# A change to a kernel

A Trainium2 kernel in raw Bass. Each change is traced through the code before it is run; then its result is given, and at the end why.

## The inputs

From the reference program:

~~~python
kernel_name = 'mk_adaln_d1_jaxref_r8_4039b0'
~~~

The reference program's inputs, by name, type and shape:

~~~text
L0_attn_x: float32 [8, 1024, 128]
L0_attn_qkv_w: float32 [128, 384]
L0_attn_qkv_b: float32 [384]
L0_attn_out_w: float32 [128, 128]
L0_attn_out_b: float32 [128]
L0_attn_proj: float32 [16, 8, 64]
L0_ffn_gate_w: float32 [8, 128]
L0_ffn_gate_b: float32 [8]
L0_ffn_expert_bias: float32 [8]
L0_ffn_w1: float32 [8, 128, 512]
L0_ffn_b1: float32 [8, 512]
L0_ffn_w2: float32 [8, 512, 128]
L0_ffn_b2: float32 [8, 128]
L0_c: float32 [8, 128]
L0_wmod: float32 [128, 768]
~~~

## The kernel

This version passes the check below. Parts that the changes do not touch are left out, as marked.

~~~python
from contextlib import ExitStack
import concourse.bass as bass
from concourse import mybir
P = 128
BATCH, SEQ, E = 8, 1024, 128
HEADS, HD, FEAT = 16, 8, 64
EXPERTS, DFF = 8, 512
TOKENS = BATCH * SEQ
TILES = TOKENS // P
UNROLL = 4
GROUPS = TILES // UNROLL
PER_BATCH = SEQ // P
PAIRS = HEADS // 2
HW = HD + 1
VW = 224
FW = 96
SW = 96
REGION = TOKENS + P
RW = 400
COL_X, COL_G, COL_ID = E, 2 * E, 3 * E
FTILES = TILES + EXPERTS
FUNROLL = 4
NOWHERE = 16384.0
EPS_LN, EPS_NORM = 1e-5, 1e-6
BIG = 3.0e38
F32 = mybir.dt.float32
BF16 = mybir.dt.bfloat16
I32 = mybir.dt.int32
U32 = mybir.dt.uint32
ALU = mybir.AluOpType
ACT = mybir.ActivationFunctionType
AX = mybir.AxisListType
def wait(eng, sem, value):
    if isinstance(value, int) and value <= 0:
        return
    eng.wait_ge(sem, value)
def adaln_block(nc, x, qkv_w, qkv_b, out_w, out_b, proj, gate_w, gate_b, expert_bias, w1, b1, w2, b2, c, wmod, out):
    ctx = ExitStack()
    with ctx:
        def sb(name, shape, dt=F32):
            return ctx.enter_context(nc.sbuf_tensor(name, shape, dt))
        def pb(name, shape):
            return ctx.enter_context(nc.psum_tensor(name, shape, F32))
        def sem(name):
            return ctx.enter_context(nc.semaphore(name))
        dispatch = nc.dram_tensor("dispatch", [EXPERTS * REGION, RW], F32).ap()
# ... lines 47 to 56 left out
        before = sb("before", [P, EXPERTS, EXPERTS])
        token_no = sb("token_no", [P, TILES])
        row_no = sb("row_no", [P, 1])
        eps_ln = sb("eps_ln", [P, 1])
# ... lines 61 to 91 left out
        x_in = [sb(f"x_in{k}", [P, E]) for k in range(4)]
        stats1, mv1, std1, xn1 = sb("stats1", [P, 6]), sb("mv1", [P, 2]), sb("std1", [P, 2]), sb("xn1", [P, 2, E])
# ... lines 94 to 96 left out
        q_blk = [sb(f"q_blk{k}", [P, PAIRS, 2, P]) for k in range(2)]
        kfT = sb("kfT", [P, PAIRS, P])
# ... lines 99 to 114 left out
        n_t, t_begin, t_end, t_off = (sb(n, [P, EXPERTS]) for n in ("n_t", "t_begin", "t_end", "t_off"))
        ee = sb("ee", [P, EXPERTS, EXPERTS])
        sel_a, sel_b, sel = (q_blk[0][:, :, :, :].rearrange("p j h t -> p (j h t)")[:, k * 640:k * 640 + FTILES * EXPERTS]
                             .rearrange("p (j e) -> p j e", e=EXPERTS) for k in range(3))
        valid, rows_f, exps_f, nowhere = (sb(n, [P, FTILES]) for n in ("valid", "rows_f", "exps_f", "nowhere"))
        rows_a, rows_b = sb("rows_a", [P, FTILES]), sb("rows_b", [P, FTILES])
        rows_i, exps_i = sb("rows_i", [P, FTILES], I32), sb("exps_i", [P, FTILES], I32)
        pad_at = sb("pad_at", [P, EXPERTS], U32)
        xt = [sb(f"xt{k}", [P, RW]) for k in range(4)]
        xtT = sb("xtT", [P, 2, P])
        hid, hidT = (scoresT[:, 8 * w:8 * w + 8, :].rearrange("p (k c) t -> p k (c t)", k=2) for w in range(2))
        y1, y2 = sb("y1", [P, 2, E]), sb("y2", [P, 2, E])
        res = [sb(f"res{k}", [P, E]) for k in range(4)]
        res_i = [sb(f"res_i{k}", [P, 1], U32) for k in range(4)]
        ring = pb("ring", [P, 4, 512])
        o_ps = pb("o_ps", [P, 512])
        f_ps = pb("f_ps", [P, 2, 512])
        m_ps = pb("m_ps", [P, 512])
        s = {n: sem(n) for n in (
            "waited", "weights_in", "ffn_weights_in", "pool_consts", "dve_setup", "pe_setup", "act_setup", "pool_setup",
            "x_in0", "x_in1", "x_in2", "x_in3", "ln1_steps", "std1_done", "xT_ready", "hT_done", "qkv_ready",
            "qk_done", "v_done", "s_ready", "s_masked", "q_ready", "q_lo_done", "q_hi_done", "k_ready", "k_done",
            "kf_ready", "kf_done", "o_ready", "o_copied", "f_ready", "state_steps", "oT_ready", "norm_steps",
            "onT_ready", "onT_done", "proj_ready", "ln2_steps", "std2_done", "xg_done", "h_steps", "payload_done",
            "h2T_ready", "h2T_done", "gate_ready", "gate_steps", "rank_ready", "rank_steps",
            "scat0", "scat1", "scat2", "scat3", "pads_out", "table_steps",
            "xt0", "xt1", "xt2", "xt3", "xtT_ready", "xtT_done", "hid_ready", "hid_done", "hidT_ready",
            "hidT_done", "y_ready", "y_steps", "res_done", "res_i_done", "out0", "out1", "out2", "out3")}
        x_loaded = [s[f"x_in{k}"] for k in range(4)]
        scattered = [s[f"scat{k}"] for k in range(4)]
        xt_loaded = [s[f"xt{k}"] for k in range(4)]
        stored = [s[f"out{k}"] for k in range(4)]
        N_W = 11 + HEADS
        N_FFN_LOADS = 3 + EXPERTS
        SETUP_SILU, SETUP_CT, SETUP_ROWS = 34, 36, 48
        SETUP_TABLES = SETUP_ROWS + 2 + 2 * BATCH
        SETUP_DONE = SETUP_TABLES + 1
        PADS_KNOWN, TABLES_DONE = 1, 22
        x_t = x.rearrange("b (n p) e -> (b n) p e", p=P).rearrange("t p e -> (t p) e")
        out_rows = out.rearrange("b s e -> (b s) e")
        def steps(engine, body, first, last):
            lo, hi = 1, GROUPS - 1
            for n in range(first, lo * UNROLL):
                body(n, n // UNROLL, n % UNROLL, lambda k, n=n: 0 <= n + k < TILES)
            with engine.Fori(lo, hi) as i:
                for u in range(UNROLL):
                    body(i * UNROLL + u, i, u, lambda k: True)
            for n in range(hi * UNROLL, last + 1):
                body(n, n // UNROLL, n % UNROLL, lambda k, n=n: 0 <= n + k < TILES)
        def ffn_steps(engine, body):
            last = FTILES // FUNROLL - 1
            for m in range(-2, FUNROLL):
                body(m, m // 4, m % 4, lambda k, m=m: 0 <= m + k < FTILES)
            with engine.Fori(1, last) as i:
                for u in range(FUNROLL):
                    body(i * FUNROLL + u, i, u, lambda k: True)
            for m in range(last * FUNROLL, FTILES + 1):
                body(m, m // 4, m % 4, lambda k, m=m: 0 <= m + k < FTILES)
        def y_ps(k):
            return o_ps[:, 0:E] if k == 0 else f_ps[:, 0, 0:E]
        def settled(eng):
            eng.sem_inc(s["waited"], 1)
        FIRST, LAST = -3, TILES + 2
        block = ctx.enter_context(nc.Block())
        @block.sync
        def _(sp):
            def load(dst, src, signal):
                sp.dma_start(dst, src).then_inc(s[signal], 16)
            load(c_sb[:, :], c, "weights_in")
            load(wmod_sb[:, :], wmod, "weights_in")
            load(wqkv_sb[:, :], qkv_w, "weights_in")
            load(wo_sb[:, :], out_w, "weights_in")
            load(gw_nat[:, :], gate_w, "weights_in")
            load(vb_row[:, :], qkv_b[2 * E:3 * E][None, :].to_broadcast([P, E]), "weights_in")
            load(ob_row[:, :], out_b[None, :].to_broadcast([P, E]), "weights_in")
            load(gb_row[:, :], gate_b[None, :].to_broadcast([P, EXPERTS]), "weights_in")
            load(eb_row[:, :], expert_bias[None, :].to_broadcast([P, EXPERTS]), "weights_in")
            with nc.allow_non_contiguous_dma(reason="bias columns"):
                load(qb_col[:, :], qkv_b[0:E][:, None], "weights_in")
                load(kb_col[:, :], qkv_b[E:2 * E][:, None], "weights_in")
            for t in range(4):
                sp.dma_start(x_in[t][:, :], x_t[t * P:(t + 1) * P, :]).then_inc(x_loaded[t], 16)
            sp.wait_ge(s["pool_consts"], 2)
            for h in range(HEADS):
                load(proj_bd[h * HD:(h + 1) * HD, h * FEAT:(h + 1) * FEAT], proj[h, :, :], "weights_in")
            load(w1_sb[:, :, :], w1.rearrange("e d f -> d e f"), "ffn_weights_in")
            for e in range(EXPERTS):
                load(w2_sb[:, e, :].rearrange("p (c d) -> p c d", c=DFF // P),
                     w2[e, :, :].rearrange("(c p) d -> p c d", p=P), "ffn_weights_in")
            load(b1_row[:, :, :], b1.rearrange("e f -> (e f)")[None, :].to_broadcast([P, EXPERTS * DFF])
                 .rearrange("p (e f) -> p e f", e=EXPERTS), "ffn_weights_in")
            load(b2_row[:, :, :], b2.rearrange("e f -> (e f)")[None, :].to_broadcast([P, EXPERTS * E])
                 .rearrange("p (e f) -> p e f", e=EXPERTS), "ffn_weights_in")
            with sp.Fori(1, GROUPS) as i:
                for u in range(4):
                    t = i * 4 + u
                    sp.wait_ge(s["ln1_steps"], (t - 4) * 4 + 4)
                    settled(sp)
                    sp.wait_ge(s["xg_done"], t - 3)
                    settled(sp)
                    sp.dma_start(x_in[u][:, :], x_t[bass.ds(t * P, P), :]).then_inc(x_loaded[u], 16)
            sp.wait_ge(s["table_steps"], TABLES_DONE)
            for k in range(4):
                sp.wait_ge(scattered[k], 16 * GROUPS)
            sp.wait_ge(s["pads_out"], 16 * EXPERTS)
            def load_rows(j, u):
                settled(sp)
                at = sp.value_load(rows_i[0:1, bass.ds(j, 1)], min_val=0, max_val=EXPERTS * REGION - P)
                sp.dma_start(xt[u][:, :], dispatch[bass.ds(at, P), :]).then_inc(xt_loaded[u], 16)
            for u in range(4):
                load_rows(u, u)
            with sp.Fori(1, FTILES // 4) as i:
                for u in range(4):
                    sp.wait_ge(s["res_done"], (i - 1) * 4 + u + 1)
                    settled(sp)
                    sp.wait_ge(s["res_i_done"], (i - 1) * 4 + u + 1)
                    load_rows(i * 4 + u, u)
        @block.gpsimd
        def _(pool):
            g = nc.gpsimd
            g.memset(proj_bd[:, 0:512], 0.0).then_inc(s["pool_consts"], 1)
            g.memset(proj_bd[:, 512:1024], 0.0).then_inc(s["pool_consts"], 1)
            g.memset(ident[:, :], 0.0).then_inc(s["pool_consts"], 1)
            g.memset(causal[:, :], 1.0).then_inc(s["pool_consts"], 1)
            g.memset(earlier[:, :], 1.0).then_inc(s["pool_consts"], 1)
            g.memset(batch_sel[:, :, :], 0.0).then_inc(s["pool_consts"], 1)
            g.memset(before[:, :, :], 1.0).then_inc(s["pool_consts"], 1)
            g.memset(ones[:, :], 1.0).then_inc(s["pool_consts"], 1)
            pool.wait_ge(s["pool_consts"], 8)
            g.affine_select(out=ident[:, :], in_=ident[:, :], compare_op=ALU.not_equal, fill=1.0, base=0,
                            pattern=[[-1, P]], channel_multiplier=1).then_inc(s["pool_consts"], 1)
# ... lines 246 to 251 left out
            g.affine_select(out=before[:, :, :], in_=before[:, :, :], compare_op=ALU.is_gt, fill=0.0, base=0,
                            pattern=[[1, EXPERTS], [-1, EXPERTS]], channel_multiplier=0).then_inc(s["pool_consts"], 1)
            g.iota(iota_i[:, 0:FTILES], pattern=[[1, FTILES]], base=0, channel_multiplier=0).then_inc(s["pool_consts"], 1)
            g.iota(iota_i[:, 80:88], pattern=[[-1, EXPERTS]], base=EXPERTS, channel_multiplier=0).then_inc(s["pool_consts"], 1)
            g.iota(iota_i[:, 88:96], pattern=[[REGION, EXPERTS]], base=0, channel_multiplier=0).then_inc(s["pool_consts"], 1)
            g.iota(iota_i[:, 96:97], pattern=[[1, 1]], base=0, channel_multiplier=1).then_inc(s["pool_consts"], 1)
            g.iota(iota_i[:, 128:128 + TILES], pattern=[[P, TILES]], base=0, channel_multiplier=1).then_inc(s["pool_consts"], 1)
            pool.wait_ge(s["dve_setup"], SETUP_TABLES)
            g.tensor_tensor(ob_g[:, :, :], mod_bc[:, :, 0, :], ob_row[:, None, :].to_broadcast([P, GROUPS, E]),
                            ALU.mult).then_inc(s["pool_setup"], 1)
            pool.wait_ge(s["pool_setup"], 1)
            def step(n, gr, u, exists):
                def grp(k):
                    return gr + (u + k) // 4
                if exists(1):
                    t, k = n + 1, (u + 1) % 4
                    pool.wait_ge(x_loaded[k], 16 * (grp(1) + 1))
                    wait(pool, s["ln2_steps"], 5 * (n - 3) + 1)
                    settled(pool)
                    g.tensor_tensor(xg[:, k, :], x_in[k][:, :], ob_g[:, grp(1), :], ALU.add).then_inc(s["xg_done"], 1)
                if exists(-1):
                    t, k = n - 1, (u - 1) % 4
                    wait(pool, scattered[k], 16 * grp(-1))
                    settled(pool)
                    g.tensor_copy(stage[k][:, COL_G:COL_G + E], mod_bc[:, grp(-1), 3, :]).then_inc(s["payload_done"], 1)
                    g.tensor_copy(stage[k][:, COL_ID:COL_ID + 1], token_no[:, bass.ds(t, 1)]).then_inc(s["payload_done"], 1)
                    wait(pool, s["h_steps"], 2 * t)
                    pool.wait_ge(s["ln2_steps"], 5 * t + 5)
                    settled(pool)
                    g.tensor_tensor(h_tmp[:, :], xn2[:, :], mod_bc[:, grp(-1), 2, :], ALU.mult).then_inc(s["h_steps"], 1)
                    pool.wait_ge(s["h_steps"], 2 * t + 1)
                    settled(pool)
                    g.tensor_tensor(stage[k][:, 0:E], h_tmp[:, :], mod_bc[:, grp(-1), 1, :],
                                    ALU.add).then_inc(s["h_steps"], 1)
                if exists(-3):
                    t, k = n - 3, (u - 3) % 4
                    pool.wait_ge(s["rank_steps"], 4 * t + 4)
                    pool.wait_ge(s["h_steps"], 2 * t + 2)
                    pool.wait_ge(s["payload_done"], 2 * t + 2)
                    pool.wait_ge(s["ln2_steps"], 5 * t + 1)
                    settled(pool)
                    g.indirect_dma_start(out=dispatch[:, :], out_offset=bass.IndirectOffsetOnAxis(ap=slot_i[k][:, 0:1], axis=0),
                                         in_=stage[k][:, :], in_offset=None).then_inc(scattered[k], 16)
            steps(pool, step, FIRST, LAST)
            pool.wait_ge(s["table_steps"], PADS_KNOWN)
            for e in range(EXPERTS):
                g.indirect_dma_start(out=dispatch[:, :], out_offset=bass.IndirectOffsetOnAxis(ap=pad_at[:, e:e + 1], axis=0),
                                     in_=pad_rows[:, :], in_offset=None).then_inc(s["pads_out"], 16)
            def finish(j, u, i):
                wait(pool, stored[u], 16 * i)
                pool.wait_ge(s["y_steps"], 3 * j + 3)
                g.tensor_tensor(res[u][:, :], y2[:, u % 2, :], xt[u][:, COL_X:COL_X + E], ALU.add).then_inc(s["res_done"], 1)
                pool.wait_ge(s["res_done"], j + 1)
                settled(pool)
                g.indirect_dma_start(out=out_rows, out_offset=bass.IndirectOffsetOnAxis(ap=res_i[u][:, 0:1], axis=0),
                                     in_=res[u][:, :], in_offset=None, bounds_check=TOKENS - 1,
                                     oob_is_err=False).then_inc(stored[u], 16)
            for u in range(4):
                finish(u, u, 0)
            with pool.Fori(1, FTILES // 4) as i:
                for u in range(4):
                    finish(i * 4 + u, u, i)
            for u in range(4):
                pool.wait_ge(stored[u], 16 * (FTILES // 4))
        @block.scalar
        def _(act):
            a = nc.scalar
            act.wait_ge(s["weights_in"], 16 * N_W)
            a.activation(c_tmp[:, 0, :], c_sb[:, :], ACT.Exp, scale=-1.0).then_inc(s["act_setup"], 1)
            def step(n, gr, u, exists):
                def grp(k):
                    return gr + (u + k) // 4
                if exists(2):
                    t = n + 2
                    act.wait_ge(s["xT_ready"], t + 1)
                    wait(act, s["qkv_ready"], t)
                    b2_ = grp(2)
                    settled(act)
                    a.activation(hT[:, :], m_ps[:, 0:P], ACT.Identity, scale=caT_g(b2_),
                                 bias=saT_g(b2_)).then_inc(s["hT_done"], 1)
                    act.wait_ge(s["qkv_ready"], t + 1)
                    wait(act, s["kf_ready"], 2 * (n + 2 - 2) + 2)
                    a.activation(qkT[:, u % 2, 0, :], m_ps[:, 0:P], ACT.Identity, bias=qb_col[:, 0:1]).then_inc(s["qk_done"], 1)
                    a.activation(qkT[:, u % 2, 1, :], m_ps[:, P:2 * P], ACT.Identity, bias=kb_col[:, 0:1]).then_inc(s["qk_done"], 1)
                base = 2 * (u + 1)
                if exists(1):
                    t, par = n + 1, (u + 1) % 2
                    wait(act, s["o_ready"], n + 1 - 1)
                    for h in range(2):
                        act.wait_ge(s["q_ready"], 2 * t + h + 1)
                        a.activation(q_blk[par][0:64, 4 * h:4 * h + 4, 0, :],
                                     ring[0:64, (base + 4 + h) % 4, :].rearrange("p (j t) -> p j t", j=4),
                                     ACT.Relu).then_inc(s["q_lo_done"], 1)
                if exists(-1):
                    act.wait_ge(s["onT_ready"], n)
                    wait(act, s["proj_ready"], n - 1)
                    a.activation(onT[:, :], m_ps[:, 0:P], ACT.Copy).then_inc(s["onT_done"], 1)
                if exists(1):
                    t = n + 1
                    wait(act, s["s_ready"], 4 * n + 4)
                    for h in range(2):
                        act.wait_ge(s["k_ready"], 2 * t + h + 1)
                        a.activation(kfT[:, 4 * h:4 * h + 4, :],
                                     ring[:, (base + 6 + h) % 4, :].rearrange("p (j t) -> p j t", j=4),
                                     ACT.Relu).then_inc(s["k_done"], 1)
                if exists(-1):
                    act.wait_ge(s["ln2_steps"], 5 * (n - 1) + 3)
                    a.activation(std2[:, 0:1], mv2[:, 1:2], ACT.Sqrt, bias=eps_ln[:, 0:1]).then_inc(s["std2_done"], 1)
                if exists(-2):
                    act.wait_ge(s["h2T_ready"], n - 1)
                    wait(act, s["gate_ready"], n - 2)
                    a.activation(h2T[:, :], m_ps[:, 0:P], ACT.Copy).then_inc(s["h2T_done"], 1)
                if exists(1):
                    t, par = n + 1, (u + 1) % 2
                    wait(act, s["f_ready"], n + 1 - 1)
                    for h in range(2):
                        act.wait_ge(s["kf_ready"], 2 * t + h + 1)
                        a.activation(kf[par][:, 512 * h:512 * h + 512], ring[:, (base + 8 + h) % 4, :],
                                     ACT.Relu).then_inc(s["kf_done"], 1)
                if exists(3):
                    act.wait_ge(s["ln1_steps"], 4 * (n + 3) + 2)
                    a.activation(std1[:, 0:1], mv1[:, 1:2], ACT.Sqrt, bias=eps_ln[:, 0:1]).then_inc(s["std1_done"], 1)
            def caT_g(i):
                return caT[:, :, :].rearrange("p b k -> p (b k)")[:, bass.ds(i, 1)]
            def saT_g(i):
                return saT[:, :, :].rearrange("p b k -> p (b k)")[:, bass.ds(i, 1)]
            act.wait_ge(s["dve_setup"], SETUP_DONE)
            steps(act, step, FIRST, LAST)
            def ffn(m, gr, u, exists):
                if exists(2):
                    act.wait_ge(s["xtT_ready"], m + 3)
                    wait(act, s["hid_ready"], m + 1)
                    a.activation(xtT[:, u % 2, :], m_ps[:, 0:P], ACT.Copy).then_inc(s["xtT_done"], 1)
                if exists(0):
                    act.wait_ge(s["hidT_ready"], m + 1)
                    wait(act, s["y_ready"], m - 1)
                    a.activation(hidT[:, u % 2, :], ring[:, 2 + u % 2, :], ACT.Relu).then_inc(s["hidT_done"], 1)
            ffn_steps(act, ffn)
        @block.vector
        def _(dve):
            v = nc.vector
            count = [0]
            def setup(ins, chained=True):
                count[0] += 1
                ins.then_inc(s["dve_setup"], 1)
                if chained:
                    dve.wait_ge(s["dve_setup"], count[0])
# ... lines 399 to 457 left out
            def step(n, gr, u, exists):
                def grp(k):
                    return gr + (u + k) // 4
                base = 2 * (u + 1)
                def mask(k):
                    dve.wait_ge(s["s_ready"], 4 * n + k + 1)
                    v.tensor_tensor(scoresT[:, 4 * k:4 * k + 4, :],
                                    ring[:, (base + k) % 4, :].rearrange("p (j t) -> p j t", j=4),
                                    causal[:, None, :].to_broadcast([P, 4, P]), ALU.mult).then_inc(s["s_masked"], 1)
                if exists(0):
                    wait(dve, s["o_ready"], n)
# ... lines 469 to 472 left out
                    k = (u + 2) % 4
                    dve.wait_ge(s["qk_done"], 2 * t + 2)
                    wait(dve, s["f_ready"], n - 1)
                    v.tensor_tensor(vaug[k][:, 0:HEADS * HW].rearrange("p (h d) -> p h d", h=HEADS)[:, :, 0:HD],
                                    m_ps[:, 2 * P:3 * P].rearrange("p (h d) -> p h d", h=HEADS),
                                    vb_row[:, :].rearrange("p (h d) -> p h d", h=HEADS), ALU.add).then_inc(s["v_done"], 1)
                if exists(0):
                    mask(2)
                    mask(3)
                if exists(-1):
                    t = n - 1
                    sums = m_ps[:, :].rearrange("p (h k) -> p h k", h=HEADS)
                    dve.wait_ge(s["oT_ready"], t + 1)
                    wait(dve, s["onT_ready"], n - 1)
                    v.tensor_scalar(den[:, 0, :], sums[:, :, HD], EPS_NORM, None, ALU.add).then_inc(s["norm_steps"], 1)
                    dve.wait_ge(s["norm_steps"], 3 * t + 1)
                    v.reciprocal(den[:, 1, :], den[:, 0, :]).then_inc(s["norm_steps"], 1)
                    dve.wait_ge(s["norm_steps"], 3 * t + 2)
                    v.tensor_tensor(o_n[:, :, :], sums[:, :, 0:HD], den[:, 1, :][:, :, None].to_broadcast([P, HEADS, HD]),
                                    ALU.mult).then_inc(s["norm_steps"], 1)
                if exists(1):
                    t, par = n + 1, (u + 1) % 2
# ... lines 495 to 500 left out
                if exists(-1):
                    t, k = n - 1, (u - 1) % 4
                    dve.wait_ge(s["proj_ready"], t + 1)
                    dve.wait_ge(s["xg_done"], t + 1)
                    wait(dve, scattered[k], 16 * grp(-1))
                    x1 = stage[k][:, COL_X:COL_X + E]
                    v.tensor_tensor(x1, m_ps[:, P:2 * P], xg[:, k, :], ALU.add).then_inc(s["ln2_steps"], 1)
                    dve.wait_ge(s["ln2_steps"], 5 * t + 1)
                    v.bn_stats(stats2[:, :], x1).then_inc(s["ln2_steps"], 1)
                    dve.wait_ge(s["ln2_steps"], 5 * t + 2)
                    settled(dve)
                    v.bn_aggr(mv2[:, :], stats2[:, :]).then_inc(s["ln2_steps"], 1)
                if exists(0):
                    dve.wait_ge(s["o_ready"], n + 1)
                    wait(dve, s["oT_ready"], n - 1)
                    v.tensor_copy(o_sb[u % 2][:, :], o_ps[:, :]).then_inc(s["o_copied"], 1)
                if exists(-1):
                    dve.wait_ge(s["std2_done"], n)
                    v.reciprocal(std2[:, 1:2], std2[:, 0:1]).then_inc(s["ln2_steps"], 1)
                    dve.wait_ge(s["ln2_steps"], 5 * (n - 1) + 4)
                    wait(dve, s["h_steps"], 2 * (n - 2) + 1)
                    v.tensor_scalar(xn2[:, :], stage[(u - 1) % 4][:, COL_X:COL_X + E], mv2[:, 0:1], std2[:, 1:2],
                                    ALU.subtract, ALU.mult).then_inc(s["ln2_steps"], 1)
                if exists(-3):
                    t, k = n - 3, (u - 3) % 4
# ... lines 526 to 533 left out
                    v.tensor_tensor_reduce(out=pos_m[:, :], in0=pos[:, :], in1=onehot[:, :], scale=1.0, scalar=0.0,
                                           op0=ALU.mult, op1=ALU.add, accum_out=slot[:, 0:1]).then_inc(s["rank_steps"], 1)
                    dve.wait_ge(s["rank_steps"], 4 * t + 3)
                    wait(dve, scattered[k], 16 * grp(-3))
                    v.tensor_copy(slot_i[k][:, :], slot[:, :]).then_inc(s["rank_steps"], 1)
                if exists(-2):
# ... lines 540 to 545 left out
                    v.scalar_tensor_tensor(out=score[:, :], in0=logits[:, :], scalar=top[:, 0:1], in1=expert_rank[:, :],
                                           op0=ALU.is_equal, op1=ALU.mult).then_inc(s["gate_steps"], 1)
                    dve.wait_ge(s["gate_steps"], 5 * t + 3)
                    v.reduce_max(best[:, :], score[:, :], AX.X).then_inc(s["gate_steps"], 1)
                    dve.wait_ge(s["gate_steps"], 5 * t + 4)
                    v.tensor_scalar(onehot[:, :], expert_rank[:, :], best[:, 0:1], None, ALU.is_equal).then_inc(s["gate_steps"], 1)
                if exists(0):
# ... lines 553 to 557 left out
                        r = slice(64 * half, 64 * half + 64)
                        v.tensor_tensor(new[r, 0:PAIRS * HW].rearrange("p (b j c) -> p b j c", b=2, j=4),
                                        f_ps[r, :, 0:4 * FW].rearrange("p b (j c) -> p b j c", j=4)[:, :, :, HW * half:HW * half + HW],
                                        old[r, 0:PAIRS * HW].rearrange("p (b j c) -> p b j c", b=2, j=4),
                                        ALU.add).then_inc(s["state_steps"], 1)
                    if u == 3:
                        dve.wait_ge(s["state_steps"], done + 2)
                        v.tensor_scalar(new[:, 0:PAIRS * HW], new[:, 0:PAIRS * HW], lim_hi[:, bass.ds(gr + 1, 1)],
                                        lim_lo[:, bass.ds(gr + 1, 1)], ALU.min, ALU.max).then_inc(s["state_steps"], 1)
                if exists(3):
                    t, k, par = n + 3, (u + 3) % 4, (u + 3) % 2
                    dve.wait_ge(x_loaded[k], 16 * (grp(3) + 1))
                    v.bn_stats(stats1[:, :], x_in[k][:, :]).then_inc(s["ln1_steps"], 1)
                    dve.wait_ge(s["ln1_steps"], 4 * t + 1)
                    settled(dve)
                    v.bn_aggr(mv1[:, :], stats1[:, :]).then_inc(s["ln1_steps"], 1)
                    dve.wait_ge(s["std1_done"], t + 1)
                    v.reciprocal(std1[:, 1:2], std1[:, 0:1]).then_inc(s["ln1_steps"], 1)
                    dve.wait_ge(s["ln1_steps"], 4 * t + 3)
                    wait(dve, s["xT_ready"], n + 3 - 1)
                    v.tensor_scalar(xn1[:, par, :], x_in[k][:, :], mv1[:, 0:1], std1[:, 1:2],
                                    ALU.subtract, ALU.mult).then_inc(s["ln1_steps"], 1)
            steps(dve, step, FIRST, LAST)
            n_table = [0]
            def table(ins):
                n_table[0] += 1
                ins.then_inc(s["table_steps"], 1)
                dve.wait_ge(s["table_steps"], n_table[0])
            dve.wait_ge(s["rank_steps"], 4 * TILES)
            table(v.tensor_scalar(pad_at[:, :], filled[:, :], row_no[:, 0:1], None, ALU.add))
            assert n_table[0] == PADS_KNOWN
            table(v.tensor_tensor(n_f[:, :], filled[:, :], region_at[:, :], ALU.subtract))
            table(v.tensor_scalar(n_i[:, :], n_f[:, :], float(P - 1), None, ALU.add))
            table(v.tensor_scalar(n_s[:, :], n_i[:, :], 7, None, ALU.logical_shift_right))
# ... lines 592 to 598 left out
            def over(a):
                return a[:, None, :].to_broadcast([P, FTILES, EXPERTS])
# ... lines 601 to 615 left out
            def ffn(m, gr, u, exists):
                if exists(1):
                    e = dve.value_load(exps_i[0:1, bass.ds(m + 1, 1)], min_val=0, max_val=EXPERTS - 1)
                    k = (u + 1) % 2
                    dve.wait_ge(s["hid_ready"], m + 2)
                    wait(dve, s["hidT_ready"], m)
                    v.tensor_tensor(hid[:, k, :], ring[:, k, :], b1_row[:, e, :], ALU.add).then_inc(s["hid_done"], 1)
                if exists(-1):
                    j = m - 1
                    k4 = (u - 1) % 4
                    k = k4 % 2
                    e = dve.value_load(exps_i[0:1, bass.ds(j, 1)], min_val=0, max_val=EXPERTS - 1)
                    i4 = gr + (u - 1) // 4
                    wait(dve, stored[k4], 16 * i4)
                    v.tensor_scalar(res_i[k4][:, :], xt[k4][:, COL_ID:COL_ID + 1], nowhere[:, bass.ds(j, 1)], None,
                                    ALU.add).then_inc(s["res_i_done"], 1)
                    dve.wait_ge(s["y_ready"], j + 1)
                    wait(dve, s["res_done"], j - 1)
                    v.tensor_tensor(y1[:, k, :], y_ps(k), b2_row[:, e, :], ALU.add).then_inc(s["y_steps"], 1)
                    dve.wait_ge(s["y_steps"], 3 * j + 1)
                    dve.wait_ge(s["res_i_done"], j + 1)
                    v.tensor_tensor(y2[:, k, :], y1[:, k, :], xt[k4][:, COL_G:COL_G + E], ALU.mult).then_inc(s["y_steps"], 2)
            dve.wait_ge(s["ffn_weights_in"], 16 * N_FFN_LOADS)
            ffn_steps(dve, ffn)
        @block.tensor
        def _(pe):
            mm = nc.tensor.matmul
            def tp(dst, src, n_part=P):
                return nc.tensor.transpose(dst, src, ident[0:n_part, 0:n_part])
            pe.wait_ge(s["pool_consts"], 18)
            pe.wait_ge(s["dve_setup"], SETUP_SILU)
            tp(m_ps[:, 0:BATCH], c_sb[:, :], BATCH).then_inc(s["pe_setup"], 1)
            tp(m_ps[:, 8:8 + EXPERTS], gw_nat[:, :], EXPERTS).then_inc(s["pe_setup"], 1)
            pe.wait_ge(s["dve_setup"], SETUP_CT)
            for k in range(2):
                mm(ring[0:BATCH, k, 0:384], cT[:, :], wmod_sb[:, 384 * k:384 * k + 384], start=True, stop=True).then_inc(s["pe_setup"], 1)
            pe.wait_ge(s["dve_setup"], SETUP_ROWS)
            tp(m_ps[:, 16:24], mod_rows[:, 4, :], BATCH)
            tp(m_ps[:, 24:32], mod_rows[:, 5, :], BATCH).then_inc(s["pe_setup"], 1)
            for b in range(BATCH):
                if b >= 4:
# ... lines 657 to 659 left out
            USES = [("xT", 2, [("hT_done", 1, 1)]),
# ... lines 661 to 667 left out
            def small_bank_free(use, n, exists):
                at = [name for name, _, _ in USES].index(use)
                back = 0
                while True:
# ... lines 672 to 677 left out
                    if exists(off - back):
# ... lines 679 to 682 left out
                        return
            def step(n, gr, u, exists):
                def grp(k):
                    return gr + (u + k) // 4
                base = 2 * (u + 1)
                if exists(2):
                    t, par = n + 2, u % 2
                    small_bank_free("xT", n, exists)
                    pe.wait_ge(s["ln1_steps"], 4 * t + 4)
                    tp(m_ps[:, 0:P], xn1[:, par, :]).then_inc(s["xT_ready"], 1)
                def scores(k):
                    if k < 2:
                        pe.wait_ge(s["k_done"], 2 * n + k + 1)
                    else:
                        pe.wait_ge(s["kf_done"], 2 * n + k - 1)
                    for j in (2 * k, 2 * k + 1):
                        last = mm(ring[:, (base + k) % 4, 256 * (j % 2):256 * (j % 2) + 256], kfT[:, j, :],
                                  q_blk[u % 2][:, j, :, :], start=True, stop=True)
                    last.then_inc(s["s_ready"], 1)
# ... lines 702 to 722 left out
                def features(signal, k, pos, src):
                    for j in range(4 * k, 4 * k + 4):
                        last = mm(ring[:, (base + pos) % 4, P * (j % 4):P * (j % 4) + P], proj_bd[:, P * j:P * j + P],
                                  qkT[:, (u + 1) % 2, src, :], start=True, stop=True)
                    last.then_inc(s[signal], 1)
# ... lines 728 to 733 left out
                if exists(-1):
                    pe.wait_ge(s["norm_steps"], 3 * (n - 1) + 3)
                    tp(m_ps[:, 0:P], o_n[:, :, :].rearrange("p h d -> p (h d)")).then_inc(s["onT_ready"], 1)
                if exists(1):
                    for k in range(2):
                        wait(pe, s["s_masked"], 4 * n + k + 3)
                        features("k_ready", k, 6 + k, 1)
                if exists(-1):
                    pe.wait_ge(s["onT_done"], n)
                    mm(m_ps[:, P:2 * P], onT[:, :], wo_g[:, grp(-1), :], start=True, stop=True).then_inc(s["proj_ready"], 1)
                if exists(0):
                    wait(pe, s["o_copied"], n)
                    wait(pe, s["state_steps"], 9 * gr + 2 * u)
                    pe.wait_ge(s["v_done"], n + 1)
                    pe.wait_ge(s["s_masked"], 4 * n + 4)
# ... lines 749 to 761 left out
                if exists(-2):
                    small_bank_free("h2T", n, exists)
                    pe.wait_ge(s["h_steps"], 2 * (n - 2) + 2)
                    tp(m_ps[:, 0:P], stage[(u - 2) % 4][:, 0:E]).then_inc(s["h2T_ready"], 1)
                if exists(1):
                    t = n + 1
# ... lines 768 to 783 left out
                if exists(0):
                    wait(pe, s["state_steps"], 9 * gr + 2 * u)
                    pe.wait_ge(s["kf_done"], 2 * n + 2)
                    for j in range(PAIRS):
                        last = mm(f_ps[:, j // 4, FW * (j % 4):FW * (j % 4) + FW], kf[u % 2][:, P * j:P * j + P],
                                  vaug[u % 4][:, 2 * HW * j:2 * HW * j + FW], start=True, stop=True)
                    last.then_inc(s["f_ready"], 1)
            steps(pe, step, FIRST, LAST)
            def ffn(m, gr, u, exists):
                if exists(2):
                    wait(pe, s["xtT_done"], m + 2)
                    pe.wait_ge(xt_loaded[(u + 2) % 4], 16 * (gr + (u + 2) // 4 + 1))
                    tp(m_ps[:, 0:P], xt[(u + 2) % 4][:, 0:E]).then_inc(s["xtT_ready"], 1)
                if exists(1):
                    e = pe.value_load(exps_i[0:1, bass.ds(m + 1, 1)], min_val=0, max_val=EXPERTS - 1)
                    k = (u + 1) % 2
                    pe.wait_ge(s["xtT_done"], m + 2)
                    wait(pe, s["hid_done"], m)
                    mm(ring[:, k, :], xtT[:, k, :], w1_sb[:, e, :], start=True, stop=True).then_inc(s["hid_ready"], 1)
                if exists(0):
                    pe.wait_ge(s["hid_done"], m + 1)
                    wait(pe, s["hidT_done"], m - 1)
                    for q in range(4):
                        last = tp(ring[:, 2 + u % 2, q * P:(q + 1) * P], hid[:, u % 2, q * P:(q + 1) * P])
                    last.then_inc(s["hidT_ready"], 1)
                if exists(-1):
                    k = (u - 1) % 2
                    e = pe.value_load(exps_i[0:1, bass.ds(m - 1, 1)], min_val=0, max_val=EXPERTS - 1)
                    pe.wait_ge(s["hidT_done"], m)
                    wait(pe, s["y_steps"], 3 * (m - 3) + 1)
                    for q in range(4):
                        last = mm(y_ps(k), hidT[:, k, q * P:(q + 1) * P], w2_sb[:, e, q * E:(q + 1) * E],
                                  start=(q == 0), stop=(q == 3))
                    last.then_inc(s["y_ready"], 1)
            pe.wait_ge(s["table_steps"], TABLES_DONE)
            pe.wait_ge(s["ffn_weights_in"], 16 * N_FFN_LOADS)
            ffn_steps(pe, ffn)
_INS = ["L0_attn_x", "L0_attn_qkv_w", "L0_attn_qkv_b", "L0_attn_out_w", "L0_attn_out_b", "L0_attn_proj",
        "L0_ffn_gate_w", "L0_ffn_gate_b", "L0_ffn_expert_bias", "L0_ffn_w1", "L0_ffn_b1", "L0_ffn_w2", "L0_ffn_b2",
        "L0_c", "L0_wmod"]
_OUT = ((BATCH, SEQ, E), "float32")
def kernel(**inputs):
# ... lines 826 to 830 left out
    for name in _INS:
        a = _np.ascontiguousarray(inputs[name])
        arrays[f"in_{name}"] = a
        args.append(nc.dram_tensor(f"in_{name}", a.shape, mybir.dt.from_np(a.dtype), kind="ExternalInput").ap())
    shape, dtype = _OUT
    args.append(nc.dram_tensor("out_x", shape, mybir.dt.from_np(_np.dtype(dtype)), kind="ExternalOutput").ap())
# ... lines 837 to 840 left out
~~~

## The check

Each version is built for the chip and then run in the instruction-level simulator with its race detector on. The run must end, and the outputs must be finite and agree with the reference within bounds. A version can fail by a data race, a semaphore race, a deadlock, NaN or inf, wrong values, a read of memory that it has not written, or a refusal by the build. The simulator fills memory that was never written with NaN and refuses most reads of bytes that still belong to an earlier tile. The race detector takes semaphore waits and drains, with what follows from them, as order. Queue order serves between TensorE's matmuls and transposes, except in the row-tile case below; on another engine it does not order a compute instruction's write after an earlier compute instruction's read, whatever the distance. It also counts as data races, when nothing orders them, two engines on one PSUM bank and 32-partition quadrant, reads included; two matmuls from different row tiles of one tiling mode into one bank and quadrant; and two Pool instructions in which different Q7 cores both read or both write the same 16 partitions, the cores being counted from each operand's start partition. A wait on an engine's compute instruction covers its earlier compute instructions. Most reads of SBUF or PSUM bytes last written under another tensor's name are refused, padding included.

## Change 1, to the kernel above

~~~diff
--- before.py
+++ after.py
@@ -19,7 +19,7 @@
 RW = 400
 COL_X, COL_G, COL_ID = E, 2 * E, 3 * E
 FTILES = TILES + EXPERTS
-FUNROLL = 4
+FUNROLL = 8
 NOWHERE = 16384.0
 EPS_LN, EPS_NORM = 1e-5, 1e-6
 BIG = 3.0e38
@@ -121,11 +121,13 @@
         rows_i, exps_i = sb("rows_i", [P, FTILES], I32), sb("exps_i", [P, FTILES], I32)
         pad_at = sb("pad_at", [P, EXPERTS], U32)
         xt = [sb(f"xt{k}", [P, RW]) for k in range(4)]
+        spare = q_blk[1][:, :, :, :].rearrange("p j h t -> p (j h t)")
+        xt += [spare[:, k * RW:(k + 1) * RW] for k in range(FUNROLL - 4)]
         xtT = sb("xtT", [P, 2, P])
         hid, hidT = (scoresT[:, 8 * w:8 * w + 8, :].rearrange("p (k c) t -> p k (c t)", k=2) for w in range(2))
         y1, y2 = sb("y1", [P, 2, E]), sb("y2", [P, 2, E])
-        res = [sb(f"res{k}", [P, E]) for k in range(4)]
-        res_i = [sb(f"res_i{k}", [P, 1], U32) for k in range(4)]
+        res = [kfT[:, k, :] for k in range(FUNROLL)]
+        res_i = [sb(f"res_i{k}", [P, 1], U32) for k in range(FUNROLL)]
         ring = pb("ring", [P, 4, 512])
         o_ps = pb("o_ps", [P, 512])
         f_ps = pb("f_ps", [P, 2, 512])
@@ -138,12 +140,12 @@
             "onT_ready", "onT_done", "proj_ready", "ln2_steps", "std2_done", "xg_done", "h_steps", "payload_done",
             "h2T_ready", "h2T_done", "gate_ready", "gate_steps", "rank_ready", "rank_steps",
             "scat0", "scat1", "scat2", "scat3", "pads_out", "table_steps",
-            "xt0", "xt1", "xt2", "xt3", "xtT_ready", "xtT_done", "hid_ready", "hid_done", "hidT_ready",
-            "hidT_done", "y_ready", "y_steps", "res_done", "res_i_done", "out0", "out1", "out2", "out3")}
+            *(f"xt{k}" for k in range(FUNROLL)), "xtT_ready", "xtT_done", "hid_ready", "hid_done", "hidT_ready",
+            "hidT_done", "y_ready", "y_steps", "res_done", "res_i_done", *(f"out{k}" for k in range(FUNROLL)))}
         x_loaded = [s[f"x_in{k}"] for k in range(4)]
         scattered = [s[f"scat{k}"] for k in range(4)]
-        xt_loaded = [s[f"xt{k}"] for k in range(4)]
-        stored = [s[f"out{k}"] for k in range(4)]
+        xt_loaded = [s[f"xt{k}"] for k in range(FUNROLL)]
+        stored = [s[f"out{k}"] for k in range(FUNROLL)]
         N_W = 11 + HEADS
         N_FFN_LOADS = 3 + EXPERTS
         SETUP_SILU, SETUP_CT, SETUP_ROWS = 34, 36, 48
@@ -164,12 +166,12 @@
         def ffn_steps(engine, body):
             last = FTILES // FUNROLL - 1
             for m in range(-2, FUNROLL):
-                body(m, m // 4, m % 4, lambda k, m=m: 0 <= m + k < FTILES)
+                body(m, m // FUNROLL, m % FUNROLL, lambda k, m=m: 0 <= m + k < FTILES)
             with engine.Fori(1, last) as i:
                 for u in range(FUNROLL):
                     body(i * FUNROLL + u, i, u, lambda k: True)
             for m in range(last * FUNROLL, FTILES + 1):
-                body(m, m // 4, m % 4, lambda k, m=m: 0 <= m + k < FTILES)
+                body(m, m // FUNROLL, m % FUNROLL, lambda k, m=m: 0 <= m + k < FTILES)
         def y_ps(k):
             return o_ps[:, 0:E] if k == 0 else f_ps[:, 0, 0:E]
         def settled(eng):
@@ -221,14 +223,13 @@
                 settled(sp)
                 at = sp.value_load(rows_i[0:1, bass.ds(j, 1)], min_val=0, max_val=EXPERTS * REGION - P)
                 sp.dma_start(xt[u][:, :], dispatch[bass.ds(at, P), :]).then_inc(xt_loaded[u], 16)
-            for u in range(4):
+            for u in range(FUNROLL):
                 load_rows(u, u)
-            with sp.Fori(1, FTILES // 4) as i:
-                for u in range(4):
-                    sp.wait_ge(s["res_done"], (i - 1) * 4 + u + 1)
+            with sp.Fori(1, FTILES // FUNROLL) as i:
+                for u in range(FUNROLL):
+                    sp.wait_ge(s["res_done"], (i - 1) * FUNROLL + u + 1)
                     settled(sp)
-                    sp.wait_ge(s["res_i_done"], (i - 1) * 4 + u + 1)
-                    load_rows(i * 4 + u, u)
+                    load_rows(i * FUNROLL + u, u)
         @block.gpsimd
         def _(pool):
             g = nc.gpsimd
@@ -306,13 +307,13 @@
                 g.indirect_dma_start(out=out_rows, out_offset=bass.IndirectOffsetOnAxis(ap=res_i[u][:, 0:1], axis=0),
                                      in_=res[u][:, :], in_offset=None, bounds_check=TOKENS - 1,
                                      oob_is_err=False).then_inc(stored[u], 16)
-            for u in range(4):
+            for u in range(FUNROLL):
                 finish(u, u, 0)
-            with pool.Fori(1, FTILES // 4) as i:
-                for u in range(4):
-                    finish(i * 4 + u, u, i)
-            for u in range(4):
-                pool.wait_ge(stored[u], 16 * (FTILES // 4))
+            with pool.Fori(1, FTILES // FUNROLL) as i:
+                for u in range(FUNROLL):
+                    finish(i * FUNROLL + u, u, i)
+            for u in range(FUNROLL):
+                pool.wait_ge(stored[u], 16 * (FTILES // FUNROLL))
         @block.scalar
         def _(act):
             a = nc.scalar
@@ -333,6 +334,9 @@
                     wait(act, s["kf_ready"], 2 * (n + 2 - 2) + 2)
                     a.activation(qkT[:, u % 2, 0, :], m_ps[:, 0:P], ACT.Identity, bias=qb_col[:, 0:1]).then_inc(s["qk_done"], 1)
                     a.activation(qkT[:, u % 2, 1, :], m_ps[:, P:2 * P], ACT.Identity, bias=kb_col[:, 0:1]).then_inc(s["qk_done"], 1)
+                if exists(3):
+                    act.wait_ge(s["ln1_steps"], 4 * (n + 3) + 2)
+                    a.activation(std1[:, 0:1], mv1[:, 1:2], ACT.Sqrt, bias=eps_ln[:, 0:1]).then_inc(s["std1_done"], 1)
                 base = 2 * (u + 1)
                 if exists(1):
                     t, par = n + 1, (u + 1) % 2
@@ -368,9 +372,6 @@
                         act.wait_ge(s["kf_ready"], 2 * t + h + 1)
                         a.activation(kf[par][:, 512 * h:512 * h + 512], ring[:, (base + 8 + h) % 4, :],
                                      ACT.Relu).then_inc(s["kf_done"], 1)
-                if exists(3):
-                    act.wait_ge(s["ln1_steps"], 4 * (n + 3) + 2)
-                    a.activation(std1[:, 0:1], mv1[:, 1:2], ACT.Sqrt, bias=eps_ln[:, 0:1]).then_inc(s["std1_done"], 1)
             def caT_g(i):
                 return caT[:, :, :].rearrange("p b k -> p (b k)")[:, bass.ds(i, 1)]
             def saT_g(i):
@@ -479,6 +480,19 @@
                 if exists(0):
                     mask(2)
                     mask(3)
+                if exists(3):
+                    t, k, par = n + 3, (u + 3) % 4, (u + 3) % 2
+                    dve.wait_ge(x_loaded[k], 16 * (grp(3) + 1))
+                    v.bn_stats(stats1[:, :], x_in[k][:, :]).then_inc(s["ln1_steps"], 1)
+                    dve.wait_ge(s["ln1_steps"], 4 * t + 1)
+                    settled(dve)
+                    v.bn_aggr(mv1[:, :], stats1[:, :]).then_inc(s["ln1_steps"], 1)
+                    dve.wait_ge(s["std1_done"], t + 1)
+                    v.reciprocal(std1[:, 1:2], std1[:, 0:1]).then_inc(s["ln1_steps"], 1)
+                    dve.wait_ge(s["ln1_steps"], 4 * t + 3)
+                    wait(dve, s["xT_ready"], n + 3 - 1)
+                    v.tensor_scalar(xn1[:, par, :], x_in[k][:, :], mv1[:, 0:1], std1[:, 1:2],
+                                    ALU.subtract, ALU.mult).then_inc(s["ln1_steps"], 1)
                 if exists(-1):
                     t = n - 1
                     sums = m_ps[:, :].rearrange("p (h k) -> p h k", h=HEADS)
@@ -564,19 +578,6 @@
                         dve.wait_ge(s["state_steps"], done + 2)
                         v.tensor_scalar(new[:, 0:PAIRS * HW], new[:, 0:PAIRS * HW], lim_hi[:, bass.ds(gr + 1, 1)],
                                         lim_lo[:, bass.ds(gr + 1, 1)], ALU.min, ALU.max).then_inc(s["state_steps"], 1)
-                if exists(3):
-                    t, k, par = n + 3, (u + 3) % 4, (u + 3) % 2
-                    dve.wait_ge(x_loaded[k], 16 * (grp(3) + 1))
-                    v.bn_stats(stats1[:, :], x_in[k][:, :]).then_inc(s["ln1_steps"], 1)
-                    dve.wait_ge(s["ln1_steps"], 4 * t + 1)
-                    settled(dve)
-                    v.bn_aggr(mv1[:, :], stats1[:, :]).then_inc(s["ln1_steps"], 1)
-                    dve.wait_ge(s["std1_done"], t + 1)
-                    v.reciprocal(std1[:, 1:2], std1[:, 0:1]).then_inc(s["ln1_steps"], 1)
-                    dve.wait_ge(s["ln1_steps"], 4 * t + 3)
-                    wait(dve, s["xT_ready"], n + 3 - 1)
-                    v.tensor_scalar(xn1[:, par, :], x_in[k][:, :], mv1[:, 0:1], std1[:, 1:2],
-                                    ALU.subtract, ALU.mult).then_inc(s["ln1_steps"], 1)
             steps(dve, step, FIRST, LAST)
             n_table = [0]
             def table(ins):
@@ -622,19 +623,19 @@
                     v.tensor_tensor(hid[:, k, :], ring[:, k, :], b1_row[:, e, :], ALU.add).then_inc(s["hid_done"], 1)
                 if exists(-1):
                     j = m - 1
-                    k4 = (u - 1) % 4
-                    k = k4 % 2
+                    slot_ = (u - 1) % FUNROLL
+                    k = slot_ % 2
                     e = dve.value_load(exps_i[0:1, bass.ds(j, 1)], min_val=0, max_val=EXPERTS - 1)
-                    i4 = gr + (u - 1) // 4
-                    wait(dve, stored[k4], 16 * i4)
-                    v.tensor_scalar(res_i[k4][:, :], xt[k4][:, COL_ID:COL_ID + 1], nowhere[:, bass.ds(j, 1)], None,
+                    turn = gr + (u - 1) // FUNROLL
+                    wait(dve, stored[slot_], 16 * turn)
+                    v.tensor_scalar(res_i[slot_][:, :], xt[slot_][:, COL_ID:COL_ID + 1], nowhere[:, bass.ds(j, 1)], None,
                                     ALU.add).then_inc(s["res_i_done"], 1)
                     dve.wait_ge(s["y_ready"], j + 1)
                     wait(dve, s["res_done"], j - 1)
                     v.tensor_tensor(y1[:, k, :], y_ps(k), b2_row[:, e, :], ALU.add).then_inc(s["y_steps"], 1)
                     dve.wait_ge(s["y_steps"], 3 * j + 1)
                     dve.wait_ge(s["res_i_done"], j + 1)
-                    v.tensor_tensor(y2[:, k, :], y1[:, k, :], xt[k4][:, COL_G:COL_G + E], ALU.mult).then_inc(s["y_steps"], 2)
+                    v.tensor_tensor(y2[:, k, :], y1[:, k, :], xt[slot_][:, COL_G:COL_G + E], ALU.mult).then_inc(s["y_steps"], 2)
             dve.wait_ge(s["ffn_weights_in"], 16 * N_FFN_LOADS)
             ffn_steps(dve, ffn)
         @block.tensor
@@ -792,8 +793,8 @@
             def ffn(m, gr, u, exists):
                 if exists(2):
                     wait(pe, s["xtT_done"], m + 2)
-                    pe.wait_ge(xt_loaded[(u + 2) % 4], 16 * (gr + (u + 2) // 4 + 1))
-                    tp(m_ps[:, 0:P], xt[(u + 2) % 4][:, 0:E]).then_inc(s["xtT_ready"], 1)
+                    pe.wait_ge(xt_loaded[(u + 2) % FUNROLL], 16 * (gr + (u + 2) // FUNROLL + 1))
+                    tp(m_ps[:, 0:P], xt[(u + 2) % FUNROLL][:, 0:E]).then_inc(s["xtT_ready"], 1)
                 if exists(1):
                     e = pe.value_load(exps_i[0:1, bass.ds(m + 1, 1)], min_val=0, max_val=EXPERTS - 1)
                     k = (u + 1) % 2
~~~

### Trace

1. The diff, in order.
 - `FUNROLL` goes from 4 to 8.
 - `xt` gains four [P, 400] views of `q_blk[1]`. `res` becomes eight views of `kfT`. `res_i` grows to eight tensors.
 - Semaphores `xt4..7` and `out4..7` are added.
 - `ffn_steps` divides by `FUNROLL`.
 - SP row loads use eight slots, and the `res_i_done` wait goes.
 - Pool `finish` loops use eight slots.
 - ACT `std1` moves ahead of the query Relu.
 - The DVE LN1 block moves from the end of a step to just after `mask(3)`.
 - The DVE and PE FFN bodies index slots modulo 8.

2. Shapes. `q_blk[1]` is 8*2*128 = 2048 fp32 per partition. The last view ends at 4*400 = 1600, so it fits. `kfT` is 8*128, which gives eight [P,128] slots, and E is 128. Both are F32 through the default of `sb`. The four old `res` tensors (2048 bytes) vanish and four one-word tensors arrive, so space shrinks.

3. Trip counts. FTILES = 72 and 72 // 8 = 9, so `last` = 8. The prologue runs m = -2..7, the loop i = 1..7 gives m = 8..63, and the tail gives m = 64..72.
 - m = -2: gr = -1, u = 6. PE uses slot 0 and waits 16*(-1+1+1) = 16.
 - m = -1: u = 7, slot 1, also 16.
 - m = 8: gr = 1, u = 0. DVE finishes j = 7 in slot 7 with turn 1 + (-1)//8 = 0, a wait for 0, which is right for a first use.
 - m = 72: gr = 9, slot 7, turn 8, so it waits 128 for eight earlier stores, the last being j = 63.
 - SP and Pool run i = 1..8, so they cover tiles 8..71. The final wait is 16*9.
 All counts agree.

4. Parity buffers. `xtT`, `hid`, `hidT`, `y1`, `y2` and the PSUM choice use u modulo 2. Eight is even, so tile parity is kept. Pool reads `y2[:, u % 2, :]`, and DVE writes slot parity `slot_ % 2`; for j = 9 both give 1. DVE waits `res_done` ≥ j-1 before y1, so Pool has finished reading y2 of tile j-2.

5. Is the removed `res_i_done` wait on SP needed? The reader at stake is DVE's `res_i[slot_] ... xt[slot_][:, COL_ID:COL_ID + 1]`. DVE waits `res_i_done` ≥ j+1 before y2. Y2 lifts `y_steps` to 3j+3, Pool waits for that before incrementing `res_done`, and SP waits `res_done` (i-1)*8+u+1 = j+1. For tile 8, SP waits 1, which implies y_steps 3 and hence res_i_done 1. The PE transpose of the old row is ordered as well, since DVE waited `y_ready` for that tile. The removed wait was redundant.

6. When do DMAs first write `q_blk[1]`? SP waits `table_steps` ≥ 22. DVE issues the tables after its whole `steps` run. There it has waited `s_ready` 4*63+4 and `o_ready` 64, which cover the PE reads of `q_blk` for tile 63. PE reached those behind the ACT and DVE writes. The `sel` views lie in `q_blk[0]`, not `q_blk[1]`. Each load writes all 400 columns under the name `q_blk1`, and PE reads only after `xt_loaded`. Closed by the `TABLES_DONE` wait.

7. First Pool write to `kfT`. `finish(0)` waits `y_steps` 3. That follows DVE work issued after `o_ready` 64 and after the last `s_ready`, so PE reads of `kfT` are over. ACT's writes preceded those reads. Reuse of slot u at turn i waits `stored[u]` ≥ 16*i before overwriting. `res_i[slot_]` is guarded by `stored[slot_]` on DVE. No different-partition Pool operands appear; each starts at partition 0.

8. Could moved LN1 deadlock? At step n, DVE reaches it after `s_ready` 4n+4. PE's printed score waits are `k_done` 2n+2 and `kf_done` 2n+2, from ACT step n-1. ACT reaches `std1` after the qk activations, which DVE had already awaited through `qk_done` 2t+2. ACT then needs only `ln1_steps` 4(n+3)+2, from bn_aggr, and DVE needs `std1_done` n+4. Neither needs the later query Relu. The scores of tile n read the query block made one step earlier. At n = -3 only tile 0's LN1 exists, and both engines meet directly.

9. Other waits of that block. `xT_ready` n+2 comes from PE step n-1. `x_loaded` for tile n+3 needs `ln1_steps` 4(n-1)+4 and `xg_done` n. Pool makes that xg at the start of step n-2, behind its step n-3, which needs `ln2_steps` 5(n-4)+5 and `rank_steps` of tile n-6: both DVE step n-3. No cycle. At the end, n = 61..66 skip LN1 on both engines.

10. Buffers of LN1. Writing `stats1` follows the earlier wait 4(t-1)+3. `mv1` is rewritten after wait 4t+1, which covers the previous normalisation, and ACT's read was covered by `std1_done`. ACT's rewrite of `std1[:, 0:1]` waits 4t+2. `xn1[:, par]` follows the transpose of t-2 through `xT_ready`.

11. Does anything lose cover, since `ln1_steps` now vouches for less of a DVE step? PE's overwrites have their own waits: `o_copied` for `o_ps`, `state_steps` 9gr+2u for `f_ps` and state, `s_masked` and `k_done`/`kf_done` for the ring. ACT's writes wait `qkv_ready`, `kf_ready`, `o_ready`, `s_ready`, `f_ready`. `std1_done` now covers less ACT work, yet DVE's ring reads come behind PE signals that await ACT. For `m_ps`, the xT write relies on `small_bank_free`, whose lines are partly left out; the wait list there, and the rank bank, cannot be checked.

12. DVE's neighbours. The norm block still has `oT_ready` and its own `norm_steps` chain. `den`, `std2` and `xn2` are guarded by `ln2_steps`, `std2_done` and `h_steps`. Nothing there reads what LN1 writes.

13. Weighing. The riskiest new access is the DMA into `xt[4..7]` in `q_blk[1]`, together with its reuse after the dropped wait. The `TABLES_DONE` wait closes the first, and `dve.wait_ge(s["res_i_done"], j + 1)` before y2 closes the second. Residual doubt sits in the hidden bank waits and in the larger number of `value_load` registers, about which the Trainium skill does not say. The forecast is a pass.

Verdict before the run: it passes the check (chance of passing: 84 in 100).

### Result

The version passed the check.

## Why change 1 passed

A near version deadlocked:

~~~text
DeadlockException: Deadlock detected!
simulate(): machine quiescent with 8 timeline(s) still parked — deadlock:
  The program has branches, so an instruction said to be still to come may never run.
  Core 0: PE is stuck at I-5845 (Matmult, kernel.py:646): xt4 (Sem158) is 0 and must be >= 16. Nothing found on this core adds to it.
  Core 0: PL is stuck at I-857 (TensorTensor, kernel.py:305): y_steps (Sem169) is 3 and must be >= 6. DVE I-3121 (TensorTensor, kernel.py:636) would add 1, but comes 8 instructions after I-3102, where DVE is stuck; 45 more instructions would add to it.
[cut]
~~~

From that version to this one:

~~~diff
--- before.py
+++ after.py
@@ -224,12 +224,11 @@
                 at = sp.value_load(rows_i[0:1, bass.ds(j, 1)], min_val=0, max_val=EXPERTS * REGION - P)
                 sp.dma_start(xt[u][:, :], dispatch[bass.ds(at, P), :]).then_inc(xt_loaded[u], 16)
-            for u in range(4):
+            for u in range(FUNROLL):
                 load_rows(u, u)
-            with sp.Fori(1, FTILES // 4) as i:
-                for u in range(4):
-                    sp.wait_ge(s["res_done"], (i - 1) * 4 + u + 1)
+            with sp.Fori(1, FTILES // FUNROLL) as i:
+                for u in range(FUNROLL):
+                    sp.wait_ge(s["res_done"], (i - 1) * FUNROLL + u + 1)
                     settled(sp)
-                    sp.wait_ge(s["res_i_done"], (i - 1) * 4 + u + 1)
-                    load_rows(i * 4 + u, u)
+                    load_rows(i * FUNROLL + u, u)
         @block.gpsimd
         def _(pool):
~~~

The easiest break was a disagreement over row slots. PE transposes tile t from `xt[t % 8]` after waiting on `xt_loaded[(u + 2) % FUNROLL]`, so each of the eight semaphores needs SP loads. `for u in range(FUNROLL): load_rows(u, u)` gives slots 0 to 7 their first 16, and `with sp.Fori(1, FTILES // FUNROLL)` gives each slot eight more loads, tiles 8 to 71. PE's highest wait is 16*9 = 144, which equals the nine loads.

The near version kept `range(4)` and `i * 4 + u` on SP. Only slots 0 to 3 were ever loaded, so the message has PE stuck on `xt4` at 0, needing 16, with "Nothing found on this core adds to it". That is PE's step m = 2, before its up-projection of tile 3. DVE, likely waiting for `hid_ready` 4 in its own step m = 2, never reaches tile 1's y steps. Pool therefore sees `y_steps` at 3 and needs 6. The deciding rule comes from code and message: a wait needs an increment on that same semaphore.

The dropped `res_i_done` wait is safe. DVE waits for it before y2, Pool waits `3 * j + 3`, and SP waits for Pool's `res_done`.

The trace in hindsight. The forecast was right. Step 3 decided it, by counting PE's slot waits and SP's turns 1 to 8. The first fill of slots 4 to 7 was only implied there, by step 1's eight slots. Step 5 closed the removed wait correctly. Step 11 rested partly on left-out lines of `small_bank_free`, and step 13's register doubt was a guess. The result shows that the build accepts the loops and that the checker found no race in the hidden bank waits. It settles nothing about the chip.

To carry over. When a ring of slots grows, check that the producer's first fill, its loop stride and its turn count all use the new size, so that every slot's semaphore gets as many increments as its consumer waits for. A removed wait is redundant if a remaining chain of waits implies it.
